# Splitting the 32x32 transpose of the softmax tile and its quadrant shuffle into two column halves with separate semaphores

A Trainium2 kernel in raw Bass, reviewed for correctness before it was run.

## The reference

~~~python
import numpy as np
import jax
import jax.numpy as jnp
def _softmax(x, axis=-1):
    return jax.nn.softmax(x, axis=axis)
def _gelu(x):
    return jax.nn.gelu(x, approximate=True)
def _silu(x):
    return jax.nn.silu(x)
def _sigmoid(x):
    return jax.nn.sigmoid(x)
def _layernorm(x, axis=-1, eps=1e-05):
    m = jnp.mean(x, axis=axis, keepdims=True)
    v = jnp.var(x, axis=axis, keepdims=True)
    return (x - m) / jnp.sqrt(v + eps)
def _scatter_add(tgt, idx, src, axis=0):
    return tgt.at[idx].add(src)
def _segment_sum(src, seg, n):
    return jax.ops.segment_sum(src, seg, n)
kernel_name = 'mk_adj_resnorm_d1_adj_r2_cd0312'
def setup_inputs(seed: int=0):
    np.random.seed(seed)
    _w = jnp.asarray
    def _rec_inputs():
        import jax
        import jax.numpy as jnp
        _gk = jax.random.key(seed)
        x = -0.000929 + 1 * jax.random.normal(jax.random.fold_in(_gk, 1), (2048, 256), jnp.float32)
        _a = jax.random.bernoulli(jax.random.fold_in(_gk, 2), 0.00390625, (2048, 2048))
        _af = _a.astype(jnp.float32)
        _af = _af * jax.random.uniform(jax.random.fold_in(_gk, 3), (2048, 2048), jnp.float32, 0.05, 5.22011)
        adj = _af
        return (x, adj)
    x, adj = _rec_inputs()
    def _L0_gnn_setup():
        import jax, jax.numpy as jnp
        import numpy as np
        N = 1024
        HID = 256
        H = 8
        key = jax.random.key(seed)
        ks = jax.random.split(key, 8)
        x = jax.random.normal(ks[0], (N, HID), dtype=jnp.float32)
        sp = jax.random.normal(ks[1], (N, N), dtype=jnp.float32)
        zero_mask = jax.random.uniform(ks[2], (N, N)) < 0.2
        spatial_encoding = jnp.where(zero_mask, 0.0, sp)
        edge_encoding = jax.random.normal(ks[3], (N, N), dtype=jnp.float32)
        s = 1.0 / np.sqrt(HID)
        Wq = jax.random.normal(ks[4], (HID, HID * H), dtype=jnp.float32) * s
        Wk = jax.random.normal(ks[5], (HID, HID * H), dtype=jnp.float32) * s
        Wv = jax.random.normal(ks[6], (HID, HID * H), dtype=jnp.float32) * s
        Wout = jax.random.normal(ks[7], (HID * H, HID), dtype=jnp.float32) * (1.0 / np.sqrt(HID * H))
        return {'x': x, 'spatial_encoding': spatial_encoding, 'edge_encoding': edge_encoding, 'Wq': Wq, 'Wk': Wk, 'Wv': Wv, 'Wout': Wout}
    _L0_gnn_all = _L0_gnn_setup()
    _L0_gnn_in = {k: v for k, v in _L0_gnn_all.items() if k in ('Wq', 'Wk', 'Wv', 'Wout')}
    del _L0_gnn_all
    return {'x': x, 'adj': adj, 'L0_gnn_Wq': _L0_gnn_in['Wq'], 'L0_gnn_Wk': _L0_gnn_in['Wk'], 'L0_gnn_Wv': _L0_gnn_in['Wv'], 'L0_gnn_Wout': _L0_gnn_in['Wout']}
def reference(x, adj, L0_gnn_Wq, L0_gnn_Wk, L0_gnn_Wv, L0_gnn_Wout):
    import jax
    import jax.numpy as jnp
    def _L0_gnn_ref(x, spatial_encoding, edge_encoding, Wq, Wk, Wv, Wout):
        import jax, jax.numpy as jnp
        import numpy as np
        N = 1024
        HID = 256
        H = 8
        n, d = x.shape
        h = Wq.shape[1] // d
        scale = d ** (-0.5)
        q = (x @ Wq).reshape(h, n, d)
        k = (x @ Wk).reshape(h, n, d)
        v = (x @ Wv).reshape(h, n, d)
        a = jnp.einsum('hnd,hmd->hnm', q, k) * scale
        a = a + spatial_encoding + edge_encoding
        mask = spatial_encoding == 0.0
        a = jnp.where(mask, -1000000.0, a)
        a = jax.nn.softmax(a, axis=-1)
        a = jnp.where(mask, 0.0, a)
        out = jnp.einsum('hnm,hmd->hnd', a, v)
        out = out.transpose(1, 0, 2).reshape(n, h * d)
        return out @ Wout
    x = _layernorm(x + _L0_gnn_ref(x, adj, adj, L0_gnn_Wq, L0_gnn_Wk, L0_gnn_Wv, L0_gnn_Wout), axis=-1)
    return x
_drawn_inputs = setup_inputs
def setup_inputs(seed=0):
    import zlib
    import numpy as np
    out = dict(_drawn_inputs(seed))
    spreads = {}
    factors = {}
    for name, (base, spread) in spreads.items():
        noise = np.random.default_rng([zlib.crc32(name.encode()), seed]).standard_normal(out[name].shape)
        drawn = base * np.exp(spread * noise) if base else spread * noise
        out[name] = jnp.asarray(drawn.astype(out[name].dtype))
    for name, factor in factors.items():
        out[name] = (out[name] * factor).astype(out[name].dtype)
    return out
~~~

## The kernel before

This version passed the check below.

~~~python
from contextlib import ExitStack
import concourse.bass as bass
from concourse import mybir
F32 = mybir.dt.float32
F32R = mybir.dt.float32r
U8 = mybir.dt.uint8
ALU = mybir.AluOpType
ACT = mybir.ActivationFunctionType
AX_X = mybir.AxisListType.X
P = 128
BANK = 512
HI, LO = 0, 1
BIG = 2.0 ** 100
FLOOR = -1.0e6
NO_FLOOR = -(2.0 ** 120)
LOWEST = -3.0e38
EPS = 1e-5
QUAD, QUADS = 32, 4
LAG = 3
RING = 6
SLOTS = 5
LO_EVERY = 2
def graph_attention_layernorm(nc, x, adj, wq, wk, wv, wout, out):
    N, D = x.shape
    H = wq.shape[1] // D
    C = N // (N // H)
    R = N // H
    KC = D // P
    HALVES = R // P
    TILES = C * HALVES
    BANKS = N // BANK
    TPB = BANK // P
    CHUNKS = N // P
    ALL = H * TILES
    SCALE = float(D) ** -0.5
    assert C == H and KC == 2 and HALVES == 2 and BANKS == 4 and BANK == KC * R and TILES == 16
    with ExitStack() as ctx:
        def sem(name):
            return ctx.enter_context(nc.semaphore(name))
        def sbuf(name, shape, dt=F32, where=ctx):
            return where.enter_context(nc.sbuf_tensor(name, shape, dt))
        m_dram = nc.dram_tensor("m_dram", [TILES, P, N], F32, kind="Internal").ap()
        y_acc = sbuf("y_acc", [P, TILES, D])
        ident = sbuf("ident", [P, P])
        k_split = sbuf("k_split", [P, 2, KC, N], F32R)
        v_split = sbuf("v_split", [P, CHUNKS, 2, D], F32R)
        q_split = [sbuf(f"q_split{i}", [P, 2, KC, R], F32R) for i in range(2)]
        vt_split = [sbuf(f"vt_split{i}", [P, 2, KC, R], F32R) for i in range(2)]
        before = ExitStack()
        raw_places = []
        for i in range(SLOTS + 1):
            sbuf(f"high_place{i}", [P, KC, D], where=before)
            raw_places.append(sbuf(f"raw_w{i}", [P, KC, D], where=before))
        sbuf("high_place_x", [P, HALVES, D], where=before)
        raw_x = sbuf("raw_x", [P, HALVES, D], where=before)
        raw_slot, raw_wout = raw_places[:SLOTS], raw_places[SLOTS]
        before.close()
        w_slot = [sbuf(f"w_slot{i}", [P, 2, KC, D], F32R) for i in range(SLOTS)]
        w_out = sbuf("w_out", [P, 2, KC, D], F32R)
        x_t = sbuf("x_t", [P, 2, KC, R], F32R)
        m_sb = [sbuf(f"m_sb{i}", [P, N]) for i in range(2)]
        t_p = sbuf("t_p", [P, N])
        blocks = [sbuf(f"blocks{i}", [P, N]) for i in range(2)]
        p_turned = sbuf("p_turned", [P, N])
        p_split = [sbuf(f"p_split{i}", [P, 2, N], F32R) for i in range(2)]
        ONE_PLACE = TILES - 2
        adj_place = [blocks[1][:, i * BANK:(i + 1) * BANK] for i in range(BANKS)]
        def turned_place(tau):
            return blocks[(tau - ONE_PLACE + 1) % 2 if tau >= ONE_PLACE else 0]
        def turned_before(tau):
            return tau - 1 if tau < ONE_PLACE else tau - 2 if tau > ONE_PLACE else None
        by_pool, by_dve = {}, {}
        for a in range(TILES * BANKS):
            t, q = divmod(a, BANKS)
            kind = by_pool if q in ((2,) if t == 0 else (1, 2, 3)) else by_dve
            kind[a] = len(kind) + 1
        def mark_before(a):
            earlier = [e for e in by_pool if e < a and e % BANKS % 2 == a % BANKS % 2]
            return max(earlier) if earlier else None
        zero_mark = [sbuf(f"zero_mark{i}", [P, BANK], U8) for i in range(3)]
        small = sbuf("small", [P, 180])
        taken = [0]
        def part_of_small(n):
            taken[0] += n
            return small[:, taken[0] - n:taken[0]]
        maxima = part_of_small(TILES * (BANKS + 1)).rearrange("p (t b) -> p t b", t=TILES)
        neg_max, row_sum, floor_exp, rdenom, count, no_mask = (part_of_small(TILES) for _ in range(6))
        chunk_count = part_of_small(BANKS)
        ln = sbuf("ln", [P, 144])
        bn = ln[:, 0:6]
        mean_var = ln[:, 8:8 + 2 * TILES].rearrange("p (t s) -> p t s", s=2)
        var_eps, std, rstd, newton, inv = (ln[:, 64 + i * TILES:64 + (i + 1) * TILES] for i in range(5))
        y_bank = [ctx.enter_context(nc.psum_tensor(f"y_bank{i}", [P, BANK], F32)) for i in range(2)]
        bank = [ctx.enter_context(nc.psum_tensor(f"bank{i}", [P, BANK], F32)) for i in range(RING)]
        ident_filled, ident_ready = sem("ident_filled"), sem("ident_ready")
        x_loaded = sem("x_loaded")
        w_loaded = [sem(f"w_loaded{i}") for i in range(SLOTS)]
        w_hi, w_lo = sem("w_hi"), sem("w_lo")
        wout_loaded, wout_hi, wout_lo = sem("wout_loaded"), sem("wout_hi"), sem("wout_lo")
        y_loaded = [sem(f"y_loaded{i}") for i in range(2)]
        projected, proj_hi = sem("projected"), sem("proj_hi")
        scores_done = sem("scores_done")
        emptied = [sem(f"emptied{i}") for i in range(RING)]
        max_ready, exp_done, floor_done = sem("max_ready"), sem("exp_done"), sem("floor_done")
        turned = sem("turned")
        shuffled = [sem(f"shuffled{i}") for i in range(QUADS)]
        p_hi, p_lo = sem("p_hi"), sem("p_lo")
        denom_ready, rdenom_ready = sem("denom_ready"), sem("rdenom_ready")
        y_done, y_half, y_added = sem("y_done"), sem("y_half"), sem("y_added")
        adj_loaded = [sem(f"adj_loaded{i}") for i in range(4)]
        marked, m_scaled, m_by_pool, m_by_dve = sem("marked"), sem("m_scaled"), sem("m_by_pool"), sem("m_by_dve")
        counted, floor_part, floors = sem("counted"), sem("floor_part"), sem("floors")
        m_stored = [sem(f"m_stored{i}") for i in range(2)]
        m_loaded = [sem(f"m_loaded{i}") for i in range(2)]
        bn_ready, mv_ready, ln_var, ln_std = sem("bn_ready"), sem("mv_ready"), sem("ln_var"), sem("ln_std")
        ln_step, normed, stored = sem("ln_step"), sem("normed"), sem("stored")
        adj_rows = adj.rearrange("(f p c) j -> c f p j", f=HALVES, c=C)
        x_pairs = x.rearrange("(f p c) e -> c p f e", f=HALVES, c=C)
        out_tokens = out.rearrange("(f p c) e -> f p c e", f=HALVES, c=C)
        y_tokens = y_acc[:].rearrange("p (c f) e -> p f c e", f=HALVES)
        TERMS = [(a, b, k) for k in range(KC) for a, b in ((HI, HI), (HI, LO), (LO, HI))]
        home, nth, fills = {}, {}, [0] * RING
        def give_home(key):
            r = len(home) % RING
            fills[r] += 1
            home[key] = (r, fills[r])
            if key[0] != "s":
                nth[key] = len(nth)
        w_order = {}
        def in_order(key):
            give_home(key)
            if key[0] in ("k", "q", "vt"):
                w_order[key] = len(w_order)
        LAST_Q = 2 * (C - 2)
        TURN_X = LAST_Q + 1
        FIRST_V = {(0, 3): (("vt", 0), ("vt", 1)), (1, 0): (("v", 0), ("vt", 2)), (1, 1): (("v", 1), ("vt", 3)),
                   (1, 2): (("v", 2), ("vt", 4)), (1, 3): (("v", 3), ("vt", 5)), (2, 0): (("v", 4), ("vt", 6)),
                   (2, 1): (("v", 5), ("vt", 7)), (2, 2): (("v", 6),), (2, 3): (("v", 7),)}
        LATER_V = {(1, 2): (("vt", 0),), (1, 3): (("vt", 1),), (2, 0): (("v", 0), ("vt", 2), ("v", 1), ("vt", 3)),
                   (2, 1): (("v", 2), ("vt", 4)), (2, 2): (("v", 3), ("vt", 5)), (2, 3): (("v", 4), ("vt", 6)),
                   (3, 0): (("v", 5), ("vt", 7)), (3, 1): (("v", 6), ("v", 7))}
        FIRST_K = {(0, 0): (4, 5), (0, 1): (6, 7)}
        NEXT_K = {(TILES - 1, 0): (0,), (TILES - 1, 1): (1, 2), (TILES - 1, 2): (3, 4), (TILES - 1, 3): (5, 6)}
        def due(tau, b):
            h, t = divmod(tau, TILES)
            if h >= H:
                return
            for c in FIRST_K.get((t, b), ()) if h == 0 else ((C - 1,) if (t, b) == (0, 0) else ()):
                yield "k", h, c
            if t % 2 == 0 and t <= LAST_Q and b == (2 if tau == 0 else 1):
                yield "q", h, t // 2 + 1
            for kind, c in (LATER_V if h else FIRST_V).get((t, b), ()):
                yield kind, h, c
            if h + 1 < H:
                if (t, b) == (TURN_X, 3):
                    yield "x", h + 1
                if (t, b) == (TILES - 2, 2):
                    yield "q", h + 1, 0
                for c in NEXT_K.get((t, b), ()):
                    yield "k", h + 1, c
        def keys_due(tau):
            return tau % TILES == TILES - 1 and tau < ALL - 1
        START = (("k", 0, 0), ("k", 0, 1), ("q", 0, 0), ("k", 0, 2), ("k", 0, 3))
        in_order(("x", 0))
        for key in START:
            in_order(key)
        for tau in range(ALL):
            for b in range(BANKS):
                in_order(("s", tau, b))
                for key in due(tau, b):
                    in_order(key)
        w_keys = list(w_order)
        W_FROM = {"k": wk, "q": wq, "vt": wv}
        LAST_TILES = ALL - 2
        EARLY_NORM = TILES - 4
        NORM_PARTS = [slice(0, EARLY_NORM), slice(EARLY_NORM, TILES - 2), slice(TILES - 2, TILES)]
        FIRST_NORM = slice(0, 3)
        def q_slot(h, c):
            return q_split[(h * C + c) % 2]
        def halves(bank_ap):
            return bank_ap[:].rearrange("p (o r) -> p o r", o=2)
        def place_of(key, part):
            kind, h = key[0], key[1]
            if kind == "x":
                return x_t[:, part]
            if kind == "k":
                return k_split[:, part, :, key[2] * R:(key[2] + 1) * R]
            if kind == "q":
                return q_slot(h, key[2])[:, part]
            if kind == "vt":
                return vt_split[key[2] % 2][:, part]
            return v_split[:, key[2] * HALVES:(key[2] + 1) * HALVES, part, :]
        def w_of(key):
            return w_slot[w_order[key] % SLOTS]
        def w_columns(n):
            kind, _, c = w_keys[n]
            return W_FROM[kind].rearrange("(k p) n -> p k n", p=P)[:, :, c * D:(c + 1) * D]
        def rows_of(w, h):
            return w[h * R:(h + 1) * R, :].rearrange("(a p) e -> p a e", p=P)
        def quad(i):
            return slice(i * QUAD, (i + 1) * QUAD)
        def m_piece(a):
            t, q = divmod(a, BANKS)
            rows = BANK // C
            return m_sb[t % 2][:].rearrange("p (c r) -> p c r", c=C)[:, :, q * rows:(q + 1) * rows]
        def moved_by_sync(tau):
            return QUADS - 1 if tau < ALL - 1 else QUADS // 2
        def by_chunk(ap):
            return ap.rearrange("p (j i b) -> p j i b", i=QUADS, b=QUAD)
        with nc.Block() as block:
            @block.sync
            def _(sp):
                def load_x(h):
                    if h:
                        sp.wait_ge(projected, nth["q", h - 1, C - 1] + 1)
                    sp.dma_start(raw_x[:], rows_of(x, h)).then_inc(x_loaded, 16)
                def load_w(n):
                    sp.dma_start(raw_slot[n % SLOTS][:], w_columns(n)).then_inc(w_loaded[n % SLOTS], 16)
                def load_wout(h):
                    if h:
                        sp.wait_ge(projected, nth["v", h - 1, C - 1] + 1)
                    sp.dma_start(raw_wout[:], rows_of(wout, h)).then_inc(wout_loaded, 16)
                def m_of(a):
                    if a in by_pool:
                        sp.wait_ge(m_by_pool, by_pool[a])
                    else:
                        sp.wait_ge(m_by_dve, by_dve[a])
                def load_adj(t, q):
                    if t >= TILES:
                        return
                    if t:
                        m_of((t - 1) * BANKS + q)
                    sp.dma_start(adj_place[q], adj_rows[t // 2, t % 2][:, q * BANK:(q + 1) * BANK]
                                 ).then_inc(adj_loaded[q], 16)
                def store_m(t):
                    for a in (t * BANKS, t * BANKS + 2, t * BANKS + 3):
                        m_of(a)
                    if t >= 2:
                        sp.wait_ge(m_stored[t % 2], 16 * (t // 2))
                    sp.dma_start(m_dram[t], m_sb[t % 2][:]).then_inc(m_stored[t % 2], 16)
                def load_y(c):
                    if c >= 2:
                        sp.wait_ge(y_loaded[c % 2], 16 * (c // 2))
                    sp.dma_start(y_acc[:, c * HALVES:(c + 1) * HALVES], x_pairs[c]).then_inc(y_loaded[c % 2], 16)
                def shuffle(tau, i):
                    if i == 0:
                        sp.wait_ge(turned, tau + 1)
                    if tau:
                        sp.wait_ge(p_lo, 4 * (tau - 1) + i + 1)
                    for j in range(moved_by_sync(tau)):
                        sp.dma_start(p_turned[quad(j), i * BANK:(i + 1) * BANK],
                                     turned_place(tau)[quad(i), j * BANK:(j + 1) * BANK]).then_inc(shuffled[i], 16)
                load_x(0)
                load_w(1)
                load_adj(0, 0)
                load_w(2)
                load_w(3)
                load_adj(0, 1)
                load_w(4)
                load_adj(0, 2)
                load_adj(0, 3)
                load_wout(0)
                for q in range(BANKS):
                    load_adj(1, q)
                for tau in range(ALL + 1):
                    h, t = divmod(tau, TILES)
                    if h == 0:
                        store_m(t)
                        load_adj(t + 2, 0)
                        if t % 2:
                            load_y(t // 2)
                    for i in range(QUADS):
                        if tau:
                            shuffle(tau - 1, i)
                        if i == 1 and t == LAST_Q and h + 1 < H:
                            load_x(h + 1)
                    if h == 0:
                        for q in range(1, BANKS):
                            load_adj(t + 2, q)
                    if t == 5 and h + 1 < H:
                        load_wout(h + 1)
                def store_out(first, stop):
                    for f in range(HALVES):
                        sp.dma_start(out_tokens[f][:, first:stop], y_tokens[:, f, first:stop]).then_inc(stored, 16)
                sp.wait_ge(normed, EARLY_NORM)
                store_out(0, EARLY_NORM // HALVES)
                sp.wait_ge(normed, TILES - 2)
                store_out(EARLY_NORM // HALVES, C - 1)
                for t in range(TILES - 2, TILES):
                    sp.wait_ge(normed, t + 1)
                    sp.dma_start(out_tokens[t % 2][:, t // 2], y_tokens[:, t % 2, t // 2]).then_inc(stored, 16)
                sp.wait_ge(stored, 16 * 3 * HALVES)
            @block.tensor
            def _(pe):
                def own(key):
                    r, fill = home[key]
                    if fill > 1:
                        pe.wait_ge(emptied[r], fill - 1)
                    return bank[r]
                def wait_emptied(key):
                    r, fill = home[key]
                    pe.wait_ge(emptied[r], fill)
                def project(key, left, right):
                    dst = own(key)
                    for o in range(2):
                        for i, (a, b, k) in enumerate(TERMS):
                            mm = nc.tensor.matmul(dst[:, o * R:(o + 1) * R], left[:, a, k, o * P:(o + 1) * P],
                                                  right[:, b, k, :], start=(i == 0), stop=(i == len(TERMS) - 1))
                    mm.then_inc(projected, 1)
                def project_x(key):
                    wait_emptied(("x", key[1]))
                    pe.wait_ge(w_lo, w_order[key] + 1)
                    project(key, w_of(key), x_t)
                def project_v(key):
                    kind, h, c = key
                    pe.wait_ge(wout_lo, h + 1)
                    wait_emptied(("vt", h, c))
                    project(key, vt_split[c % 2], w_out)
                def turn_x(h):
                    dst = own(("x", h))
                    pe.wait_ge(x_loaded, 16 * (h + 1))
                    for kc in range(KC):
                        for f in range(HALVES):
                            mm = nc.tensor.transpose(dst[:, kc * R + f * P:kc * R + (f + 1) * P],
                                                     raw_x[:, f, kc * P:(kc + 1) * P], ident[:])
                    mm.then_inc(projected, 1)
                def scores(tau, b):
                    h, t = divmod(tau, TILES)
                    f = t % 2
                    dst = own(("s", tau, b))
                    q = q_slot(h, t // 2)
                    if b == 0 and f == 0:
                        wait_emptied(("q", h, t // 2))
                    if t == 0:
                        wait_emptied(("k", h, 2 * b))
                        wait_emptied(("k", h, 2 * b + 1))
                    for i, (a, kk, k) in enumerate(TERMS):
                        mm = nc.tensor.matmul(dst[:], q[:, a, k, f * P:(f + 1) * P],
                                              k_split[:, kk, k, b * BANK:(b + 1) * BANK],
                                              start=(i == 0), stop=(i == len(TERMS) - 1))
                    mm.then_inc(scores_done, 1)
                def values_hi(tau, g):
                    h, t = divmod(tau, TILES)
                    y = y_bank[tau % 2]
                    if g == 0:
                        pe.wait_ge(p_hi, 4 * (tau + 1))
                        if tau >= 2:
                            pe.wait_ge(y_added, tau - 1)
                    if t == 0:
                        wait_emptied(("v", h, 2 * g))
                        wait_emptied(("v", h, 2 * g + 1))
                    for j in range(TPB * g, TPB * (g + 1)):
                        nc.tensor.matmul(y[:], p_split[tau % 2][:, HI, j * P:(j + 1) * P],
                                         v_split[:, j].rearrange("p s d -> p (s d)"), start=(j == 0), stop=False)
                def values_lo(tau, first, last):
                    y = y_bank[tau % 2]
                    if first == 0:
                        pe.wait_ge(p_lo, 4 * (tau + 1))
                    for j in range(TPB * first, TPB * (last + 1)):
                        mm = nc.tensor.matmul(y[:, 0:D], p_split[tau % 2][:, LO, j * P:(j + 1) * P],
                                              v_split[:, j, HI], start=False, stop=(j == CHUNKS - 1))
                    if last == BANKS - 1:
                        mm.then_inc(y_done, 1)
                def values(tau, g):
                    values_hi(tau, g)
                    if tau % TILES == TILES - 1 and tau < ALL - 1:
                        values_lo(tau, g, g)
                    elif g % LO_EVERY == LO_EVERY - 1:
                        values_lo(tau, g + 1 - LO_EVERY, g)
                pe.wait_ge(ident_ready, 1)
                turn_x(0)
                for key in START:
                    project_x(key)
                for tau in range(ALL + LAG):
                    for g in range(BANKS):
                        if tau < ALL:
                            scores(tau, g)
                        if LAG <= tau < LAST_TILES or tau >= ALL:
                            values(tau - LAG, g)
                        for key in due(tau, g):
                            if key[0] == "x":
                                turn_x(key[1])
                            elif key[0] == "v":
                                project_v(key)
                            else:
                                project_x(key)
                    if LAST_TILES <= tau < ALL:
                        for g in range(BANKS):
                            values(tau - LAG, g)
            @block.gpsimd
            def _(pool):
                nc.gpsimd.memset(t_p[:, 0:P], 1.0).then_inc(ident_filled, 1)
                pool.wait_ge(ident_filled, 1)
                nc.gpsimd.affine_select(out=ident[:], in_=t_p[:, 0:P], compare_op=ALU.is_equal, fill=0.0, base=0,
                                        pattern=[[-1, P]], channel_multiplier=1).then_inc(ident_ready, 1)
                split = [0]
                def lo_w(upto):
                    while split[0] < min(upto, len(w_keys)):
                        n = split[0]
                        split[0] = n + 1
                        w = w_slot[n % SLOTS]
                        pool.wait_ge(w_hi, n + 1)
                        nc.gpsimd.tensor_tensor(w[:, LO], raw_slot[n % SLOTS][:], w[:, HI].bitcast(F32),
                                                ALU.subtract).then_inc(w_lo, 1)
                def lo_wout(h):
                    pool.wait_ge(wout_hi, h + 1)
                    nc.gpsimd.tensor_tensor(w_out[:, LO], raw_wout[:], w_out[:, HI].bitcast(F32),
                                            ALU.subtract).then_inc(wout_lo, 1)
                def lo_p(tau, i):
                    hi, lo = (by_chunk(p_split[tau % 2][:, part])[:, :, i, :] for part in (HI, LO))
                    pool.wait_ge(p_hi, 4 * tau + i + 1)
                    nc.gpsimd.tensor_tensor(lo, p_turned[:, i * BANK:(i + 1) * BANK].rearrange(
                        "p (j b) -> p j b", b=QUAD), hi.bitcast(F32), ALU.subtract).then_inc(p_lo, 1)
                def add_adj(t, q):
                    a = t * BANKS + q
                    pool.wait_ge(m_scaled, by_pool[a])
                    nc.gpsimd.tensor_tensor(m_piece(a), m_piece(a), adj_place[q].rearrange("p (r c) -> p c r", c=C),
                                            ALU.add).then_inc(m_by_pool, 1)
                lo_w(3)
                for key in START:
                    lo_w(w_order[key] + 4)
                    if key == START[2]:
                        add_adj(0, 2)
                for tau in range(ALL + LAG):
                    t = tau % TILES
                    for b in range(BANKS):
                        if keys_due(tau) and b < 2:
                            for key in due(tau, b):
                                lo_w(w_order[key] + 3)
                        if 2 <= tau < ALL + 2 and b < 2:
                            lo_p(tau - 2, 2 * b)
                            if tau < ALL + 1:
                                lo_p(tau - 2, 2 * b + 1)
                        if tau + 1 < TILES and b:
                            add_adj(t + 1, b)
                        for key in due(tau, b):
                            if key in w_order:
                                lo_w(w_order[key] + 3)
                        if t == 0 and tau < ALL and b == (1 if tau == 0 else BANKS - 1):
                            lo_wout(tau // TILES)
            @block.scalar
            def _(act):
                split = [0]
                def hi_w(upto):
                    while split[0] < min(upto, len(w_keys)):
                        n = split[0]
                        split[0] = n + 1
                        w = w_slot[n % SLOTS]
                        act.wait_ge(w_loaded[n % SLOTS], 16 * (n // SLOTS + 1))
                        nc.scalar.activation(w[:, HI], raw_slot[n % SLOTS][:], ACT.Copy).then_inc(w_hi, 1)
                def load_w(n):
                    if n < len(w_keys):
                        if n >= SLOTS:
                            act.wait_ge(projected, nth[w_keys[n - SLOTS]] + 1)
                        act.dma_start(raw_slot[n % SLOTS][:], w_columns(n)).then_inc(w_loaded[n % SLOTS], 16)
                def hi_wout(h):
                    act.wait_ge(wout_loaded, 16 * (h + 1))
                    nc.scalar.activation(w_out[:, HI], raw_wout[:], ACT.Copy).then_inc(wout_hi, 1)
                def hi_of(key):
                    act.wait_ge(projected, nth[key] + 1)
                    nc.scalar.activation(place_of(key, HI), halves(bank[home[key][0]]), ACT.Copy,
                                         scale=SCALE / 2 if key[0] == "q" else 1.0).then_inc(proj_hi, 1)
                def exp_tile(tau):
                    t = tau % TILES
                    act.wait_ge(max_ready, tau + 1)
                    nc.scalar.activation(t_p[:], t_p[:], ACT.Exp, bias=neg_max[:, t:t + 1], scale=1.0,
                                         accum_out=row_sum[:, t:t + 1]).then_inc(exp_done, 1)
                    nc.scalar.activation(floor_exp[:, t:t + 1], maxima[:, t, BANKS:BANKS + 1], ACT.Exp,
                                         bias=neg_max[:, t:t + 1], scale=1.0).then_inc(floor_done, 1)
                def hi_p(tau, i):
                    if i == 0 and tau >= 2:
                        act.wait_ge(y_done, tau - 1)
                    act.wait_ge(shuffled[i], 64 * (tau + 1))
                    nc.scalar.activation(by_chunk(p_split[tau % 2][:, HI])[:, :, i, :],
                                         p_turned[:, i * BANK:(i + 1) * BANK].rearrange("p (j b) -> p j b", b=QUAD),
                                         ACT.Copy).then_inc(p_hi, 1)
                def sqrt_of(part, tiles):
                    act.wait_ge(ln_var, part + 1)
                    nc.scalar.activation(std[:, tiles], var_eps[:, tiles], ACT.Sqrt).then_inc(ln_std, 1)
                def load_m(tau):
                    if tau < TILES + 2:
                        act.wait_ge(m_stored[tau % 2], 16 * TILES // 2)
                    act.dma_start(m_sb[tau % 2][:], m_dram[tau % TILES]).then_inc(m_loaded[tau % 2], 16)
                def scale_mark(t, q):
                    a = t * BANKS + q
                    if t >= 2:
                        act.wait_ge(m_stored[t % 2], 16 * (t // 2))
                        act.wait_ge(max_ready, t - 1)
                    act.wait_ge(marked, a + 1)
                    nc.scalar.activation(m_piece(a), zero_mark[q % 2][:].rearrange("p (r c) -> p c r", c=C), ACT.Copy,
                                         scale=-BIG).then_inc(m_scaled, 1)
                def shuffle(tau, i):
                    if i == 0:
                        act.wait_ge(turned, tau + 1)
                    if tau:
                        act.wait_ge(p_lo, 4 * (tau - 1) + i + 1)
                    for j in range(moved_by_sync(tau), QUADS):
                        act.dma_start(p_turned[quad(j), i * BANK:(i + 1) * BANK],
                                      turned_place(tau)[quad(i), j * BANK:(j + 1) * BANK]).then_inc(shuffled[i], 16)
                def projected_of(tau, b):
                    for key in due(tau, b):
                        hi_of(key)
                        if key in w_order:
                            load_w(w_order[key] + SLOTS)
                            hi_w(w_order[key] + 3)
                load_w(0)
                hi_w(1)
                hi_of(("x", 0))
                hi_w(3)
                for key in START:
                    hi_of(key)
                    load_w(w_order[key] + SLOTS)
                    hi_w(w_order[key] + 4)
                    if key == START[2]:
                        scale_mark(0, 2)
                for tau in range(ALL + LAG):
                    h, t = divmod(tau, TILES)
                    if 1 <= tau <= ALL:
                        exp_tile(tau - 1)
                    if TILES <= tau + 1 < ALL:
                        load_m(tau + 1)
                    for b in range(BANKS):
                        if keys_due(tau) and b < 2:
                            projected_of(tau, b)
                        if 2 <= tau < ALL + 2 and b < 2:
                            hi_p(tau - 2, 2 * b)
                            hi_p(tau - 2, 2 * b + 1)
                        if tau + 1 < TILES and b:
                            scale_mark(t + 1, b)
                        if not (keys_due(tau) and b < 2):
                            projected_of(tau, b)
                        if tau == ALL and b == 1:
                            sqrt_of(0, NORM_PARTS[0])
                        if 1 <= tau <= ALL and b == 2:
                            for i in range(QUADS):
                                shuffle(tau - 1, i)
                        if t == 0 and tau < ALL and b == (1 if tau == 0 else BANKS - 1):
                            hi_wout(h)
                sqrt_of(1, NORM_PARTS[1])
                sqrt_of(2, NORM_PARTS[2])
            @block.vector
            def _(dve):
                def lo_of(key):
                    r = home[key][0]
                    dve.wait_ge(proj_hi, nth[key] + 1)
                    hi = place_of(key, HI).bitcast(F32)
                    if key[0] == "q":
                        nc.vector.scalar_tensor_tensor(out=place_of(key, LO), in0=halves(bank[r]), scalar=SCALE / 2,
                                                       in1=hi, op0=ALU.mult, op1=ALU.subtract
                                                       ).then_inc(emptied[r], 1)
                    else:
                        nc.vector.tensor_tensor(place_of(key, LO), halves(bank[r]), hi, ALU.subtract
                                                ).then_inc(emptied[r], 1)
                def score(tau, b):
                    r, t = home["s", tau, b][0], tau % TILES
                    dve.wait_ge(scores_done, BANKS * tau + b + 1)
                    if b == 0 and tau >= TILES:
                        dve.wait_ge(m_loaded[tau % 2], 16 * (tau // 2 - TILES // 2 + 1))
                    if b == 0 and tau:
                        dve.wait_ge(turned, tau)
                    if tau < TILES and b == 0:
                        dve.wait_ge(m_by_pool, max(n for a, n in by_pool.items() if a // BANKS == tau))
                        dve.wait_ge(m_by_dve, max(n for a, n in by_dve.items() if a // BANKS == tau))
                    nc.vector.tensor_tensor_reduce(out=t_p[:, b * BANK:(b + 1) * BANK], in0=bank[r][:],
                                                   in1=m_sb[tau % 2][:, b * BANK:(b + 1) * BANK], scale=2.0,
                                                   scalar=LOWEST, op0=ALU.add, op1=ALU.max,
                                                   accum_out=maxima[:, t, b:b + 1]).then_inc(emptied[r], 1)
                def row_max(tau):
                    t = tau % TILES
                    for b in range(BANKS):
                        r, fill = home["s", tau, b]
                        dve.wait_ge(emptied[r], fill)
                    if tau < TILES:
                        dve.wait_ge(floors, tau + 1)
                    nc.vector.tensor_reduce(neg_max[:, t:t + 1], maxima[:, t], AX_X, ALU.max,
                                            negate=True).then_inc(max_ready, 1)
                def turn(tau):
                    if tau and turned_before(tau) is not None:
                        for i in range(QUADS):
                            dve.wait_ge(shuffled[i], 64 * (turned_before(tau) + 1))
                    elif tau:
                        dve.wait_ge(m_by_pool, len(by_pool))
                        dve.wait_ge(m_by_dve, len(by_dve))
                    dve.wait_ge(exp_done, tau + 1)
                    nc.vector.transpose(turned_place(tau)[:].rearrange("p (q j b) -> p j q b", q=QUADS, b=QUAD),
                                        t_p[:].rearrange("p (j q b) -> p j q b", q=QUADS, b=QUAD)
                                        ).then_inc(turned, 1)
                def denominator(tau):
                    t = tau % TILES
                    dve.wait_ge(floor_done, tau + 1)
                    nc.vector.tensor_scalar(row_sum[:, t:t + 1], floor_exp[:, t:t + 1], count[:, t:t + 1],
                                            row_sum[:, t:t + 1], ALU.mult, ALU.add).then_inc(denom_ready, 1)
                    dve.wait_ge(denom_ready, tau + 1)
                    nc.vector.reciprocal(rdenom[:, t:t + 1], row_sum[:, t:t + 1]).then_inc(rdenom_ready, 1)
                def add_y(tau):
                    t = tau % TILES
                    y = y_acc[:, t, :]
                    if tau < TILES and t % HALVES == 0:
                        dve.wait_ge(y_loaded[t // HALVES % 2], 16 * (t // HALVES // 2 + 1))
                    dve.wait_ge(rdenom_ready, tau + 1)
                    dve.wait_ge(y_done, tau + 1)
                    nc.vector.scalar_tensor_tensor(out=y, in0=y_bank[tau % 2][:, 0:D], scalar=rdenom[:, t:t + 1], in1=y,
                                                   op0=ALU.mult, op1=ALU.add).then_inc(y_half, 1)
                    dve.wait_ge(y_half, tau + 1)
                    nc.vector.scalar_tensor_tensor(out=y, in0=y_bank[tau % 2][:, D:2 * D], scalar=rdenom[:, t:t + 1],
                                                   in1=y, op0=ALU.mult, op1=ALU.add).then_inc(y_added, 1)
                def build(t, q):
                    a = t * BANKS + q
                    mark = zero_mark[q % 2 if a in by_pool else 2]
                    dve.wait_ge(adj_loaded[q], 16 * (t + 1))
                    if t:
                        dve.wait_ge(counted, t)
                    if a in by_pool and mark_before(a) is not None:
                        dve.wait_ge(m_scaled, by_pool[mark_before(a)])
                    if a in by_dve and by_dve[a] > 1:
                        dve.wait_ge(m_by_dve, by_dve[a] - 1)
                    nc.vector.tensor_scalar(mark[:], adj_place[q], 0.0, None, ALU.is_equal, ALU.add,
                                            accum_out=chunk_count[:, q:q + 1]).then_inc(marked, 1)
                    if a in by_dve:
                        if t >= 2:
                            dve.wait_ge(m_stored[t % 2], 16 * (t // 2))
                        dve.wait_ge(marked, a + 1)
                        nc.vector.scalar_tensor_tensor(
                            out=m_piece(a), in0=mark[:].rearrange("p (r c) -> p c r", c=C), scalar=-BIG,
                            in1=adj_place[q].rearrange("p (r c) -> p c r", c=C),
                            op0=ALU.mult, op1=ALU.add).then_inc(m_by_dve, 1)
                    if q == BANKS - 1:
                        dve.wait_ge(marked, a + 1)
                        nc.vector.tensor_reduce(count[:, t:t + 1], chunk_count, AX_X, ALU.add).then_inc(counted, 1)
                        dve.wait_ge(counted, t + 1)
                        nc.vector.tensor_scalar(no_mask[:, t:t + 1], count[:, t:t + 1], 0.0, NO_FLOOR,
                                                ALU.is_equal, ALU.mult).then_inc(floor_part, 1)
                        dve.wait_ge(floor_part, t + 1)
                        nc.vector.tensor_scalar(maxima[:, t, BANKS:BANKS + 1], no_mask[:, t:t + 1], FLOOR, None,
                                                ALU.add).then_inc(floors, 1)
                def moments(t):
                    dve.wait_ge(y_added, (H - 1) * TILES + t + 1)
                    if t:
                        dve.wait_ge(mv_ready, t)
                    nc.vector.bn_stats(bn, y_acc[:, t, :]).then_inc(bn_ready, 1)
                    dve.wait_ge(bn_ready, t + 1)
                    nc.vector.bn_aggr(mean_var[:, t, :], bn).then_inc(mv_ready, 1)
                def all_vars(part, tiles):
                    dve.wait_ge(mv_ready, tiles.stop)
                    nc.vector.tensor_scalar(var_eps[:, tiles], mean_var[:, tiles, 1], EPS, None,
                                            ALU.add).then_inc(ln_var, 1)
                def inverse_std(part, tiles):
                    dve.wait_ge(ln_std, part + 1)
                    nc.vector.reciprocal(rstd[:, tiles], std[:, tiles]).then_inc(ln_step, 1)
                    dve.wait_ge(ln_step, 5 * part + 1)
                    nc.vector.tensor_tensor(newton[:, tiles], rstd[:, tiles], rstd[:, tiles],
                                            ALU.mult).then_inc(ln_step, 1)
                    dve.wait_ge(ln_step, 5 * part + 2)
                    nc.vector.tensor_tensor(inv[:, tiles], newton[:, tiles], var_eps[:, tiles],
                                            ALU.mult).then_inc(ln_step, 1)
                    dve.wait_ge(ln_step, 5 * part + 3)
                    nc.vector.tensor_scalar(newton[:, tiles], inv[:, tiles], -0.5, 1.5, ALU.mult,
                                            ALU.add).then_inc(ln_step, 1)
                    dve.wait_ge(ln_step, 5 * part + 4)
                    nc.vector.tensor_tensor(inv[:, tiles], newton[:, tiles], rstd[:, tiles],
                                            ALU.mult).then_inc(ln_step, 1)
                    dve.wait_ge(ln_step, 5 * part + 5)
                def normalise(tiles):
                    for t in range(tiles.start, tiles.stop):
                        nc.vector.tensor_scalar(y_acc[:, t, :], y_acc[:, t, :], mean_var[:, t, 0:1], inv[:, t:t + 1],
                                                ALU.subtract, ALU.mult).then_inc(normed, 1)
                def lo_p(tau, i):
                    hi, lo = (by_chunk(p_split[tau % 2][:, part])[:, :, i, :] for part in (HI, LO))
                    dve.wait_ge(p_hi, 4 * tau + i + 1)
                    nc.vector.tensor_tensor(lo, p_turned[:, i * BANK:(i + 1) * BANK].rearrange(
                        "p (j b) -> p j b", b=QUAD), hi.bitcast(F32), ALU.subtract).then_inc(p_lo, 1)
                lo_of(("x", 0))
                for q in range(BANKS):
                    build(0, q)
                    lo_of(START[q])
                lo_of(START[BANKS])
                for tau in range(ALL + LAG + 1):
                    t = tau % TILES
                    if tau == ALL:
                        turn(tau - 1)
                    if tau > LAG:
                        add_y(tau - LAG - 1)
                        if tau - LAG - 1 >= (H - 1) * TILES:
                            moments((tau - LAG - 1) % TILES)
                    if tau + 1 < TILES:
                        build(t + 1, 0)
                    if 1 <= tau < ALL:
                        turn(tau - 1)
                    for b in range(BANKS):
                        if tau < ALL:
                            score(tau, b)
                            if b == 0 and tau:
                                denominator(tau - 1)
                            if b == BANKS - 1:
                                row_max(tau)
                            if tau + 1 < TILES and b < BANKS - 1:
                                build(t + 1, b + 1)
                        for key in due(tau, b):
                            lo_of(key)
                    if tau == ALL - 1:
                        all_vars(0, NORM_PARTS[0])
                    if tau == ALL:
                        denominator(tau - 1)
                        inverse_std(0, NORM_PARTS[0])
                    if tau == ALL + 1:
                        normalise(FIRST_NORM)
                        lo_p(ALL - 1, 1)
                        lo_p(ALL - 1, 3)
                        all_vars(1, NORM_PARTS[1])
                        normalise(slice(FIRST_NORM.stop, EARLY_NORM))
                        inverse_std(1, NORM_PARTS[1])
                        normalise(NORM_PARTS[1])
                all_vars(2, NORM_PARTS[2])
                inverse_std(2, NORM_PARTS[2])
                normalise(NORM_PARTS[2])
_INS = ["x", "adj", "L0_gnn_Wq", "L0_gnn_Wk", "L0_gnn_Wv", "L0_gnn_Wout"]
def kernel(**inputs):
    import numpy as _np
    import concourse.bacc as _bacc
    from concourse.bass_utils import run_bass_kernel_spmd as _run
    nc = _bacc.Bacc("TRN2", target_bir_lowering=False, num_devices=1)
    arrays, args = {}, []
    for name in _INS:
        a = _np.ascontiguousarray(inputs[name])
        arrays[f"in_{name}_dram"] = a
        args.append(nc.dram_tensor(f"in_{name}_dram", a.shape, mybir.dt.from_np(a.dtype), kind="ExternalInput").ap())
    args.append(nc.dram_tensor("out_0_dram", inputs["x"].shape, F32, kind="ExternalOutput").ap())
    graph_attention_layernorm(nc, *args)
    r = _run(nc, [arrays], core_ids=[0])
    return r.results[0]["out_0_dram"]
~~~

## The change

The turn of each softmax tile becomes two VectorE transposes, one for column blocks 0 and 1 and one for blocks 2 and 3, so that the sync queue can start moving the first half while the second is still being transposed. Each shuffle semaphore splits into one per half, and `turned` counts two steps per tile, so a half of the turned buffer can be rewritten as soon as its own readers have finished. The last tile keeps one whole transpose, which adds 2 so the count stays uniform.

~~~diff
--- before.py
+++ after.py
@@ -102,9 +102,9 @@
         scores_done = sem("scores_done")
         emptied = [sem(f"emptied{i}") for i in range(RING)]
         max_ready, exp_done, floor_done = sem("max_ready"), sem("exp_done"), sem("floor_done")
         turned = sem("turned")
-        shuffled = [sem(f"shuffled{i}") for i in range(QUADS)]
+        shuffled = [[sem(f"shuffled{i}_{part}") for part in range(2)] for i in range(QUADS)]
         p_hi, p_lo = sem("p_hi"), sem("p_lo")
         denom_ready, rdenom_ready = sem("denom_ready"), sem("rdenom_ready")
         y_done, y_half, y_added = sem("y_done"), sem("y_half"), sem("y_added")
         adj_loaded = [sem(f"adj_loaded{i}") for i in range(4)]
@@ -204,8 +204,10 @@
             rows = BANK // C
             return m_sb[t % 2][:].rearrange("p (c r) -> p c r", c=C)[:, :, q * rows:(q + 1) * rows]
         def moved_by_sync(tau):
             return QUADS - 1 if tau < ALL - 1 else QUADS // 2
+        def in_halves(tau):
+            return tau < ALL - 1
         def by_chunk(ap):
             return ap.rearrange("p (j i b) -> p j i b", i=QUADS, b=QUAD)
         with nc.Block() as block:
             @block.sync
@@ -241,16 +243,17 @@
                 def load_y(c):
                     if c >= 2:
                         sp.wait_ge(y_loaded[c % 2], 16 * (c // 2))
                     sp.dma_start(y_acc[:, c * HALVES:(c + 1) * HALVES], x_pairs[c]).then_inc(y_loaded[c % 2], 16)
-                def shuffle(tau, i):
+                def shuffle(tau, i, columns):
                     if i == 0:
-                        sp.wait_ge(turned, tau + 1)
+                        sp.wait_ge(turned, 2 * tau + 1 if in_halves(tau) and columns.start == 0 else 2 * tau + 2)
                     if tau:
                         sp.wait_ge(p_lo, 4 * (tau - 1) + i + 1)
-                    for j in range(moved_by_sync(tau)):
+                    for j in columns:
                         sp.dma_start(p_turned[quad(j), i * BANK:(i + 1) * BANK],
-                                     turned_place(tau)[quad(i), j * BANK:(j + 1) * BANK]).then_inc(shuffled[i], 16)
+                                     turned_place(tau)[quad(i), j * BANK:(j + 1) * BANK]
+                                     ).then_inc(shuffled[i][j // 2], 16)
                 load_x(0)
                 load_w(1)
                 load_adj(0, 0)
                 load_w(2)
@@ -268,13 +271,20 @@
                         store_m(t)
                         load_adj(t + 2, 0)
                         if t % 2:
                             load_y(t // 2)
-                    for i in range(QUADS):
-                        if tau:
-                            shuffle(tau - 1, i)
-                        if i == 1 and t == LAST_Q and h + 1 < H:
-                            load_x(h + 1)
+                    if tau and in_halves(tau - 1):
+                        for i in range(QUADS):
+                            shuffle(tau - 1, i, range(0, 2))
+                            if i == 1 and t == LAST_Q and h + 1 < H:
+                                load_x(h + 1)
+                        for i in range(QUADS):
+                            shuffle(tau - 1, i, range(2, moved_by_sync(tau - 1)))
+                    elif tau:
+                        for i in range(QUADS):
+                            shuffle(tau - 1, i, range(0, moved_by_sync(tau - 1)))
+                            if i == 1 and t == LAST_Q and h + 1 < H:
+                                load_x(h + 1)
                     if h == 0:
                         for q in range(1, BANKS):
                             load_adj(t + 2, q)
                     if t == 5 and h + 1 < H:
@@ -469,9 +479,10 @@
                                          bias=neg_max[:, t:t + 1], scale=1.0).then_inc(floor_done, 1)
                 def hi_p(tau, i):
                     if i == 0 and tau >= 2:
                         act.wait_ge(y_done, tau - 1)
-                    act.wait_ge(shuffled[i], 64 * (tau + 1))
+                    act.wait_ge(shuffled[i][0], 32 * (tau + 1))
+                    act.wait_ge(shuffled[i][1], 32 * (tau + 1))
                     nc.scalar.activation(by_chunk(p_split[tau % 2][:, HI])[:, :, i, :],
                                          p_turned[:, i * BANK:(i + 1) * BANK].rearrange("p (j b) -> p j b", b=QUAD),
                                          ACT.Copy).then_inc(p_hi, 1)
                 def sqrt_of(part, tiles):
@@ -490,14 +501,15 @@
                     nc.scalar.activation(m_piece(a), zero_mark[q % 2][:].rearrange("p (r c) -> p c r", c=C), ACT.Copy,
                                          scale=-BIG).then_inc(m_scaled, 1)
                 def shuffle(tau, i):
                     if i == 0:
-                        act.wait_ge(turned, tau + 1)
+                        act.wait_ge(turned, 2 * tau + 2)
                     if tau:
                         act.wait_ge(p_lo, 4 * (tau - 1) + i + 1)
                     for j in range(moved_by_sync(tau), QUADS):
                         act.dma_start(p_turned[quad(j), i * BANK:(i + 1) * BANK],
-                                      turned_place(tau)[quad(i), j * BANK:(j + 1) * BANK]).then_inc(shuffled[i], 16)
+                                      turned_place(tau)[quad(i), j * BANK:(j + 1) * BANK]
+                                      ).then_inc(shuffled[i][j // 2], 16)
                 def projected_of(tau, b):
                     for key in due(tau, b):
                         hi_of(key)
                         if key in w_order:
@@ -556,9 +568,9 @@
                     dve.wait_ge(scores_done, BANKS * tau + b + 1)
                     if b == 0 and tau >= TILES:
                         dve.wait_ge(m_loaded[tau % 2], 16 * (tau // 2 - TILES // 2 + 1))
                     if b == 0 and tau:
-                        dve.wait_ge(turned, tau)
+                        dve.wait_ge(turned, 2 * tau)
                     if tau < TILES and b == 0:
                         dve.wait_ge(m_by_pool, max(n for a, n in by_pool.items() if a // BANKS == tau))
                         dve.wait_ge(m_by_dve, max(n for a, n in by_dve.items() if a // BANKS == tau))
                     nc.vector.tensor_tensor_reduce(out=t_p[:, b * BANK:(b + 1) * BANK], in0=bank[r][:],
@@ -574,18 +586,22 @@
                         dve.wait_ge(floors, tau + 1)
                     nc.vector.tensor_reduce(neg_max[:, t:t + 1], maxima[:, t], AX_X, ALU.max,
                                             negate=True).then_inc(max_ready, 1)
                 def turn(tau):
-                    if tau and turned_before(tau) is not None:
-                        for i in range(QUADS):
-                            dve.wait_ge(shuffled[i], 64 * (turned_before(tau) + 1))
-                    elif tau:
+                    if tau and turned_before(tau) is None:
                         dve.wait_ge(m_by_pool, len(by_pool))
                         dve.wait_ge(m_by_dve, len(by_dve))
-                    dve.wait_ge(exp_done, tau + 1)
-                    nc.vector.transpose(turned_place(tau)[:].rearrange("p (q j b) -> p j q b", q=QUADS, b=QUAD),
-                                        t_p[:].rearrange("p (j q b) -> p j q b", q=QUADS, b=QUAD)
-                                        ).then_inc(turned, 1)
+                    for part in range(2) if in_halves(tau) else (None,):
+                        if tau and turned_before(tau) is not None:
+                            for i in range(QUADS):
+                                for half in (part,) if part is not None else range(2):
+                                    dve.wait_ge(shuffled[i][half], 32 * (turned_before(tau) + 1))
+                        dve.wait_ge(exp_done, tau + 1)
+                        q = slice(0, QUADS) if part is None else slice(2 * part, 2 * part + 2)
+                        nc.vector.transpose(
+                            turned_place(tau)[:].rearrange("p (q j b) -> p j q b", q=QUADS, b=QUAD)[:, :, q],
+                            t_p[:].rearrange("p (j q b) -> p j q b", q=QUADS, b=QUAD)[:, :, q]
+                            ).then_inc(turned, 2 if part is None else 1)
                 def denominator(tau):
                     t = tau % TILES
                     dve.wait_ge(floor_done, tau + 1)
                     nc.vector.tensor_scalar(row_sum[:, t:t + 1], floor_exp[:, t:t + 1], count[:, t:t + 1],
~~~

## The check

The check is the build for the chip, then a run in the instruction-level simulator with its race detector on. The run must end, and the outputs must be finite and agree with the reference within bounds. The ways it can end:

A. it passes
B. a data race: two accesses to the same memory (SBUF, PSUM or DRAM) that nothing orders, a PSUM bank conflict among them
C. a semaphore race: a wait that different increments can meet, or an increment or clear that is not ordered with a wait and can change what the wait sees
D. deadlock or hang: instructions wait on each other for ever, whether the build finds the cycle, the simulator stops, or the run times out
E. NaN or inf turns up in an output or on the way
F. wrong values: finite, but they differ from the reference by more than the check allows
G. a read of memory that was never written or still holds another tile's data, or an access out of bounds
H. the build refuses the kernel: no space, an operand or instruction that the hardware rules do not allow, or a check of the builder such as low-precision accumulation
I. the chip stops the program with an error

## The review, before the run

**Geometry.** The output view is `p (q j b) -> p j q b`. Part 0 takes q = 0,1 and writes columns 32j + 512q + b, which is 0..1023. Part 1 writes 1024..2047. `shuffle` reads `j * BANK:(j + 1) * BANK`, so j = 0,1 read part 0 only and j = 2,3 read part 1 only, matching `shuffled[i][j // 2]`. The input slice takes the same q of `t_p`, and both sides iterate (j, q, b) with runs that are multiples of 32. The output has three free dimensions, as before. Safe.

**`turned`.** Each tile below ALL-1 = 127 adds 1 + 1, and tile 127 adds 2.
- After tile tau the value is 2·tau + 2.
- Sync waits for 2·tau + 1 before columns 0,1 and 2·tau + 2 before column 2.
- Act waits for 2·tau + 2.
- `score(tau, 0)` waits for `2 * tau`, which is both transposes of tau-1, so rewriting `t_p` is ordered.
- For tile 127, `in_halves` is false, so sync waits for 256, the final value.

All increments come from VectorE in order.

**`shuffled[i][half]`.** Below tile 127, sync issues j = 0,1 to half 0 and j = 2 to half 1, and act issues j = 3 to half 1. That is 32 per half. At tile 127, sync issues 0,1 and act 2,3, again 32 each. Every wait is 32 × (tile + 1).

Increments of consecutive tiles cannot mix. Each shuffle, first or second pass, waits for `p_lo` ≥ 4(tau-1)+i+1. That follows `p_hi`, and `hi_p` waited for both halves of tau-1. A partial sum therefore never stands in for an earlier tile.

**Turned buffer reuse.** Through tile 13 there is one buffer. Part 0 of `turn` waits for half 0 of the previous tile for all four i, and part 1 for half 1. Second-half DMAs still reading columns 1024 and up are disjoint from part 0's write. From tile 15 on, the wait names tau-2, the last user of that place. Tile 14 enters `blocks[1]` after all `m_by_pool` and `m_by_dve` counts. Tile 127 waits for both halves of 125. Safe.

**`p_turned`.** Both passes repeat the `p_lo` wait for their i. `hi_p` waits for both halves, and the `lo` readers wait for `p_hi`. Safe.

**Deadlock.** Column 2 now waits behind the `p_lo` waits of all four i in the first pass.
- Those need pool trip tau, b ≤ 1, which needs act, PE and VectorE trip tau. None of these consumes shuffle tau-1. Its first readers are `hi_p` in trip tau+1 and `turn` in trip tau+1 at the earliest.
- `load_x` at t = 12 now precedes column 2 of every i. It waits for q 7, projected at PE b = 1 of that trip. The bank of q 7 is six allocations after score (tau-1, 0), emptied in VectorE trip tau-1. Its weights were split around t = 8.
- The old code already held i = 2,3 behind this same wait.
- Part 1's wait in trip tau+1 needs at most sync's second pass and act's b = 2 of trip tau, both reachable.

No cycle.

**Build.** There are about 65 semaphores, under the 256 on the core, of which some are reserved. Conditional iterables in `for` are legal Python. Arithmetic, PSUM use and accumulation flags are untouched.

**Least trusted place.** `.then_inc(turned, 2 if part is None else 1)` on the final transpose. The Trainium skill's overview page lists compute increments as 1, so a builder check could object. Nothing shown says that a larger immediate is refused, and the counts are right if it is accepted.

Chances: A 0.85, B 0.03, C 0.03, D 0.03, E 0.005, F 0.015, G 0.005, H 0.03, I 0.005.

Forecast: A

## The result

The version passed the check. It also gave the right result on a Trainium2 chip.

## Why

The version passed the simulator check and gave the right result on a chip. No run leaves out a part of the change, so the account below comes from the code.

**The split matches the DMA columns.** The output view is `"p (q j b) -> p j q b"`, so q is the outermost factor of the turned row. The slice `[:, :, q]` for part 0 (q = 0, 1) covers columns 0..1023, and part 1 covers 1024..2047. `shuffle` reads `j * BANK:(j + 1) * BANK` and signals `shuffled[i][j // 2]`. Columns 0, 1 therefore come only from part 0, and columns 2, 3 only from part 1. A split over the view's j axis would have put part of each transpose into all four 512-column blocks. The first DMAs would then have read bytes that the second transpose was still to write (not run).

**`turned` stays uniform.** Each of tiles 0..126 adds 1 + 1, and tile 127 adds 2, so the value after tile tau is 2·tau + 2.
- On a split tile, sync may start columns 0, 1 at `2 * tau + 1`, when part 0 is done.
- Column 2 and Act's column 3 wait for `2 * tau + 2`.
- `score` waits for `2 * tau` before it overwrites `t_p`, so both halves of the previous tile have read it.

Had the last transpose added 1, the count would have ended at 255. Sync's and Act's waits for 256 would then never have been met (not run). Had Act waited for `2 * tau + 1`, column 3 could have been read before part 1 wrote it (not run).

**`shuffled` counts are 32 per half for every tile.** Below tile 127, half 0 gets two DMAs from sync, and half 1 gets one from sync and one from Act. At tile 127 sync issues j = 0, 1 and Act issues j = 2, 3. A wait for `32 * (tau + 1)` is thus the full count. A later tile cannot fill it early: every shuffle after tile 0's waits for `p_lo` of the tile before. That follows `p_hi`, and `hi_p` waits on both halves. One shared semaphore with a wait for half the count could have been met by either half (not run).

**Reuse of the turned buffer.** Part 0 waits for half 0 of `turned_before(tau)` for all four i, and part 1 waits for half 1. Half-1 DMAs still in flight read columns that part 0 does not write. Tile 14 first takes `blocks[1]`, where `adj_place` lies. It waits there for all of `m_by_pool` and `m_by_dve`, ahead of both parts.

**`p_turned`.** Both sync passes and Act repeat `wait_ge(p_lo, 4 * (tau - 1) + i + 1)`, so no 512-column block i is overwritten before its `lo` reader finishes.

**Sync's new order.** Column 2 now follows the first pass over all i, and at t = 12 also `load_x`. Those waits need `lo_p` in the same trip and the last q projection. The first consumers of this shuffle are `hi_p` one trip later and `turn` one trip later at the earliest (two once both places are in use), so nothing it waits for needs column 2.

**Not settled.** No timing is shown, so whether the overlap helps is unknown. The pass does not say which of the waits are strictly needed.

## On a chip

A simulator pass does not by itself fix how DMA completions interleave on hardware. The Trainium skill's "DMA: Bandwidth & Descriptors" page says that an intermediate semaphore value does not tell which bytes have landed, and the code waits on each half's `shuffled` semaphore only for multiples of its full 32. This version did give the right result on a Trainium2 chip, but nothing shown says over how many runs.

## The review in hindsight

The forecast was right. Two steps decided it. The geometry step found that part 0 "writes columns 32j + 512q + b, which is 0..1023", which makes the halves disjoint both for the transposes and for the DMAs. The `turned` step worked the count through to 256 at the last tile.

The deadlock step was also needed, because the change reorders one queue. It counted out that the bank of the last q projection is the one score (tau-1, 0) used, and it named the first readers of the delayed column.

The increment of 2 on a compute instruction was named as the least trusted place. It was left at the general rule that compute semaphores step by 1, since no printed line could close it. The run shows that it is accepted.

## What to carry to other kernels

When one producer step is split so that consumers can start early, check that the split axis is the one the consumers slice by, so that a consumer started early reads bytes of the finished half alone. Where the halves can complete in either order, as DMAs can, give each half its own completion semaphore, wait for its full count, and check that the next round's increments cannot fill that count early. Recompute every wait on a counter whose step per trip changed, including the trip that keeps the unsplit form. When the split reorders one queue, list the waits that now stand before the delayed work and show that none of them needs it.
